# A change to a kernel

A Trainium2 kernel in raw Bass. Each change is traced through the code before it is run; then its result is given, and at the end why.

## The inputs

From the reference program:

~~~python
kernel_name = 'mk_gnn_resnorm_d4_gnn_r32_b4bd69'
~~~

The reference program's inputs, by name, type and shape:

~~~text
x: float32 [50000, 128]
src: int32 [50000]
dst: int32 [50000]
edge_attr_128: float32 [50000, 128]
edge_weight1: float32 [50000, 1]
L0_gnn_W: float32 [128, 128]
L0_gnn_b: float32 [128]
L0_gnn_ln_gamma: float32 [128]
L0_gnn_ln_beta: float32 [128]
L1_gnn_ln_in_g: float32 [128]
L1_gnn_ln_in_b: float32 [128]
L1_gnn_Wq: float32 [3, 128, 256]
L1_gnn_bq: float32 [3, 256]
L1_gnn_Wk: float32 [3, 128, 256]
L1_gnn_bk: float32 [3, 256]
L1_gnn_Wv: float32 [3, 128, 256]
L1_gnn_bv: float32 [3, 256]
L1_gnn_We: float32 [3, 1, 256]
L1_gnn_Wskip: float32 [3, 128, 128]
L1_gnn_bskip: float32 [3, 128]
L1_gnn_ln_g: float32 [3, 128]
L1_gnn_ln_b: float32 [3, 128]
L2_gnn_adj_norm_sp: float32 [1]
L2_gnn_W_l: float32 [128, 128]
L2_gnn_b_l: float32 [128]
L2_gnn_W_r: float32 [128, 128]
L2_gnn_gamma: float32 [128]
L2_gnn_beta: float32 [128]
L3_gnn_Wq: float32 [128, 128]
L3_gnn_bq: float32 [128]
L3_gnn_Wk: float32 [128, 128]
L3_gnn_bk: float32 [128]
L3_gnn_Wv: float32 [128, 128]
L3_gnn_bv: float32 [128]
L3_gnn_We: float32 [128, 128]
L3_gnn_Wskip: float32 [128, 128]
L3_gnn_bskip: float32 [128]
L3_gnn_Wbeta: float32 [384, 1]
L3_gnn_ln_gamma: float32 [128]
L3_gnn_ln_beta: float32 [128]
~~~

## The kernel

This version passes the check below. Parts that the changes do not touch are left out, as marked.

~~~python
from contextlib import ExitStack
import math
import concourse.bass as bass
import concourse.mybir as mybir
import numpy as np
F32 = mybir.dt.float32
BF16 = mybir.dt.bfloat16
F16 = mybir.dt.float16
I32 = mybir.dt.int32
ALU = mybir.AluOpType
ACT = mybir.ActivationFunctionType
AX = mybir.AxisListType
P = 128
D = 128
J = 7
U = 4
SCORE, SHARE = 2, 1
EAHEAD = 5
JN = 7
UB = 8
RING = 4
LEAD, DRAIN = 5, 3
AHEAD = 4
GROUPS = [(0, 4), (4, 7)]
NG = len(GROUPS)
FAR = float(1 << 20)
SMALL = 2.0 ** -70
LOW = -1.0e30
EPS = 1.0e-5
SRC, PLACE, SAME, END, WGT, NODE, OWN1, OWN2, MEAN, REAL = range(10)
FIELDS = 10
def padded(n):
    return -(-n // (P * JN * UB)) * P * JN * UB
def turns(eng, n, body, cut=None):
    cut = 1 if cut is None else min(cut, n - 1)
    body(0)
    if cut > 1:
        with eng.Fori(1, cut) as t:
            body(t)
    for t in range(max(cut, 1), n):
        body(t)
def wait(eng, sem, value, passed=None):
    if isinstance(value, int) and value <= 0:
        return
    eng.wait_ge(sem, value)
    if passed is not None and not isinstance(value, int):
        eng.sem_inc(passed, 1)
class Chain:
    def __init__(self, eng, sem, per=0):
        self.eng, self.sem, self.per, self.base, self.n = eng, sem, per, 0, 0
    def at(self, chunk):
        self.base, self.n = chunk * self.per, 0
    def __call__(self, ins):
        self.n += 1
        ins.then_inc(self.sem, 1)
        self.eng.wait_ge(self.sem, self.base + self.n)
    def end(self):
        assert self.n == self.per, (self.n, self.per)
class Span:
# ... lines 60 to 65 stand in the diff
    def __init__(self, nc, args, outs):
        self.nc = nc
        self.a = args
        self.out = outs
        self.NR = args["x"].shape[0]
        self.COLS = self.NR // P
        self.NB = self.COLS // J
# ... lines 73 to 79 stand in the diff
        handle = self.nc.alloc_semaphore(self.name(what))
        self.sems.append(handle)
        return handle
    def end_phase(self):
        self.nc.clear_and_free_semaphores(self.sems)
        self.nc.all_engine_barrier()
        self.sems = []
    def name(self, what):
        self.names += 1
        return f"{what}_{self.names}"
def rows(table, j=JN):
    n = table.shape[0] // P * P
    return table[0:n].rearrange("(p b j) d -> p b (j d)", p=P, j=j)
def wide(col, n):
    return col.to_broadcast([P, n])
class Chunk:
    def __init__(self, k, t, u, lag=0):
        self.t, self.u = t, u + lag
        self.n = t * UB + self.u
        self.there = not isinstance(t, int) or 0 <= self.n < k.NB
    def slot(self, ring):
        return self.u % ring
    def count(self, per, more):
        return self.n * per + more
    def use(self, ring):
        return self.t * (UB // ring) + self.u // ring
def column(k, t, u, lag, j):
    return Chunk(k, t, u, lag + j // J), j % J
class Steps:
    def __init__(self, eng, sem, passed, shared=False):
        self.passed = passed
        self.eng, self.sem, self.shared, self.per, self.chunk, self.n = eng, sem, shared, None, None, 0
    def at(self, chunk):
        if not self.shared and self.per is not None:
            self.eng.sem_inc(self.passed, 1)
            self.eng.sem_clear(self.sem)
        self.chunk, self.n = chunk, 0
    def put(self, *steps):
        steps[-1].then_inc(self.sem, 1)
        self.n += 1
    def land(self):
        wait(self.eng, self.sem, self.chunk.count(self.per, self.n) if self.shared and self.per is not None else self.n)
    def __call__(self, *independent):
        self.put(*independent)
        self.land()
    def before_form_without_wait(self, passed):
        if self.shared and not isinstance(self.chunk.t, int):
            self.eng.sem_inc(passed, 1)
    def end(self):
        assert self.per in (None, self.n)
        self.per = self.n
class Order:
    def __init__(self, eng, sems, passed):
        self.eng, self.sems, self.passed = eng, sems, passed
        self.count, self.now = [0] * len(sems), 0
    def begin(self, turn):
        self.now = turn % len(self.sems)
        if self.count[self.now]:
            self.eng.wait_ge(self.sems[self.now], self.count[self.now])
            self.eng.sem_inc(self.passed, 1)
            self.eng.sem_clear(self.sems[self.now])
        self.count[self.now] = 0
    def put(self, ins):
        ins.then_inc(self.sems[self.now], 1)
        self.count[self.now] += 1
        return self.now, self.count[self.now]
    def land(self, mark):
        self.eng.wait_ge(self.sems[mark[0]], mark[1])
def walk(k, eng, one, lead, drain, cut=None):
# ... lines 149 to 153 left out
    turns(eng, k.TN, body, cut)
    for u in range(UB, UB + drain):
        one(k.TN - 1, u)
# ... lines 157 to 248 left out
def setup(k):
    nc, A = k.nc, k.a
    NB, COLS, T = k.NB, k.COLS, k.T
    early = k.early
    with ExitStack() as c:
        sb = lambda n, s, d=F32: c.enter_context(nc.sbuf_tensor(k.name(n), s, d))
        ps = lambda n: c.enter_context(nc.psum_tensor(k.name(n), [P, 512], F32))
        sem = lambda n: k.semaphore(n)
# ... lines 257 to 260 left out
        a0, a1, count, before = cols("a0"), cols("a1"), cols("count"), cols("before")
# ... lines 262 to 265 left out
        info = sb("info", [P, COLS, 2], I32)
# ... lines 267 to 282 left out
        table = sb("table", [P, COLS])
# ... lines 284 to 300 left out
        with nc.Block(no_gpsimd_drain=True) as b:
            @b.sync
            def _(sp):
# ... lines 304 to 306 left out
                sp.dma_start(src_i[:], flat(A["src"])).then_inc(loaded, 16)
                sp.dma_start(w_in[:], A["weight"].rearrange("(p c) o -> p (c o)", p=P)).then_inc(loaded, 16)
                src = A["src"].rearrange("(p b j) -> p b j", p=P, j=J)
                def one(t, u):
                    if isinstance(t, int) and t == 0 and u == UB - 1:
                        with nc.allow_non_contiguous_dma(reason="columns of gains"):
                            for tile, ap in k.raw.loads:
                                sp.dma_start(tile, ap).then_inc(raw_in, 16)
                    ch = Chunk(early, t, u, EAHEAD)
                    if ch.there:
                        wait(sp, got_in[ch.slot(UB)], ch.use(UB) * 16 * J)
                        sp.dma_start(idx[:, ch.slot(UB), :], src[:, ch.n, :]).then_inc(idx_in[ch.slot(UB)], 16)
                    ch = Chunk(early, t, u)
                    if ch.there:
                        wait(sp, got_in[ch.slot(UB)], (ch.use(UB) + 1) * 16 * J)
                        sp.dma_start(rows(k.xsrc)[:, ch.n, :], got[:, ch.slot(UB)].rearrange("p j d -> p (j d)")).then_inc(put_out[ch.slot(UB)], 16)
                walk(early, sp, one, EAHEAD, 0)
                sp.wait_ge(raw_in, 16 * len(k.raw.loads))
                sp.wait_ge(made, 1)
                sp.dma_start(k.meta.rearrange("p b f j -> p (b f j)"),
                             rec[:].rearrange("p b f j -> p (b f j)")).then_inc(stored, 16)
                sp.dma_start(k.info.rearrange("(p c) f -> p (c f)", p=P), info[:].rearrange("p c f -> p (c f)")).then_inc(stored, 16)
                sp.dma_start(k.share.rearrange("(p c) f -> p (c f)", p=P), share[:]).then_inc(stored, 16)
                sp.dma_start(k.inner.rearrange("p b j -> p (b j)"), inner[:]).then_inc(stored, 16)
                sp.wait_ge(stored, 64)
                for u in range(UB):
                    sp.wait_ge(put_out[u], early.TN * 16)
            @b.gpsimd
            def _(pool):
                pool.memset(k.ident[:], 0.0).then_inc(pooled, 1)
                pool.memset(k.ones[:], 1.0).then_inc(pooled, 1)
                pool.memset(k.ones_bf[:], 1.0).then_inc(pooled, 1)
                pool.memset(k.root[:], -0.5).then_inc(pooled, 1)
                pool.memset(k.eps[:, 0:1], PieceNorm.LN_SCALE * EPS).then_inc(pooled, 1)
                pool.memset(k.eps[:, 1:2], PieceNorm.LN_SCALE * EPS / 4).then_inc(pooled, 1)
                pool.memset(upper[:], 1.0).then_inc(pooled, 1)
                pool.memset(lower[:], 1.0).then_inc(pooled, 1)
                pool.wait_ge(pooled, 8)
                pool.iota(slot_i[:], pattern=[[1, COLS]], base=0, channel_multiplier=COLS).then_inc(consts, 1)
                pool.affine_select(out=k.ident[:], in_=k.ident[:], compare_op=ALU.not_equal, fill=1.0, base=0,
                                   pattern=[[-1, P]], channel_multiplier=1).then_inc(consts, 1)
                pool.affine_select(out=upper[:], in_=upper[:], compare_op=ALU.is_gt, fill=0.0, base=0,
                                   pattern=[[1, P]], channel_multiplier=-1).then_inc(consts, 1)
                pool.affine_select(out=lower[:], in_=lower[:], compare_op=ALU.is_gt, fill=0.0, base=0,
                                   pattern=[[-1, P]], channel_multiplier=1).then_inc(consts, 1)
                pool.iota(iota_i[:], pattern=[[1, max(COLS, P)]], base=0, channel_multiplier=0).then_inc(consts, 1)
                def one(t, u):
                    ch, i = Chunk(early, t, u), u % UB
                    wait(pool, idx_in[i], (ch.use(UB) + 1) * 16, passed)
                    wait(pool, put_out[i], ch.use(UB) * 16, passed)
                    for j in range(J):
                        pool.indirect_dma_start(got[:, i, j, :], None, A["x"],
                                                bass.IndirectOffsetOnAxis(ap=idx[:, i, j : j + 1], axis=0)).then_inc(got_in[i], 16)
# ... lines 360 to 365 stand in the diff
                    ins = act.activation(end_t[0:n, i, :], part_ps[0:n, i * P : (i + 1) * P], ACT.Copy)
                ins.then_inc(end_copied, 1)
                act.wait_ge(end_copied, 1)
                for i in range(END_BLOCKS):
                    a, z = i * END_COLS, min((i + 1) * END_COLS, COLS)
                    for s in range(3):
                        act.dma_start(k.end_rows[a:z, s, :], end_t[0 : z - a, i, :]).then_inc(end_out, 16)
                act.wait_ge(rooting, 1)
                act.activation(guess[:], rad[:], ACT.Ln).then_inc(rooted, 1)
                act.wait_ge(rooted, 1)
                act.activation(guess[:], guess[:], ACT.Exp, scale=-0.5).then_inc(rooted, 1)
                act.wait_ge(end_out, 16 * 3 * END_BLOCKS)
            @b.vector
            def _(dve):
                step = Chain(dve, done)
                dve.wait_ge(loaded, 80)
                step(dve.tensor_copy(dst[:], dst_i[:]))
                step(dve.tensor_copy(nxt[:], nxt_i[:]))
                step(dve.tensor_copy(prv[:], prv_i[:]))
                step(dve.tensor_tensor(end[:], dst[:], nxt[:], ALU.not_equal))
                dve.nop().then_inc(ended, 1)
                step(dve.tensor_tensor(tmp[:], dst[:], prv[:], ALU.is_equal))
                step(dve.memset(tmp[:, 0:1], 0.0))
                step(dve.tensor_copy(field(recf, SAME), col(tmp)))
                step(dve.tensor_copy(field(recf, END), col(end)))
                step(dve.tensor_copy(field(rec, SRC), col(src_i)))
                step(dve.tensor_copy(field(recf, WGT), col(w_in)))
                step(dve.tensor_copy(k.head_node[:], dst_i[:, 0:1]))
                dve.wait_ge(consts, 5)
                step(dve.tensor_copy(k.spread[:], k.ident[:]))
                step(dve.memset(k.spread[0:1, 0:1], 0.0))
                step(dve.memset(k.spread[0:1, 1:P], -1.0))
                step(dve.tensor_copy(slot[:], slot_i[:]))
                step(dve.tensor_copy(iota[:], iota_i[:]))
                step(dve.tensor_copy(iota_h[:], iota[:]))
                step(dve.tensor_tensor(upto[:], slot[:], end[:], ALU.mult))
                step(dve.tensor_scalar(tmp[:], end[:], -FAR, FAR, ALU.mult, ALU.add))
                step(dve.tensor_tensor(a0[:], upto[:], tmp[:], ALU.add))
                v, o = a0, a1
                for b_ in range(k.BITS):
                    s = 1 << b_
                    step(dve.tensor_tensor(o[:, 0 : COLS - s], v[:, 0 : COLS - s], v[:, s:COLS], ALU.min))
                    step(dve.tensor_copy(o[:, COLS - s : COLS], v[:, COLS - s : COLS]))
                    v, o = o, v
                later = v
                step(dve.scalar_tensor_tensor(tmp[:], end[:], -1.0, upto[:], ALU.add, ALU.add))
                step(dve.memset(lo[:], 0.0))
                step(dve.tensor_tensor_scan(before[:], lo[:], tmp[:], -1.0, ALU.add, ALU.max))
                step(dve.tensor_scalar(head[:], dst[:], dst[:, 0:1], None, ALU.is_equal))
                step(dve.tensor_tensor(head[:], head[:], end[:], ALU.mult))
                step(dve.tensor_reduce(any_end[:], head[:], AX.X, ALU.add))
                step(dve.tensor_tensor(tmp[:], head[:], slot[:], ALU.mult))
# ... lines 418 to 514 left out
                step(dve.tensor_copy(table[:], table_ps[:, 0:COLS]))
# ... lines 516 to 522 left out
                step(dve.tensor_copy(info[:, :, 0], tmp[:]))
# ... lines 524 to 526 left out
                step(dve.tensor_copy(table[:], table_ps[:, 0:COLS]))
# ... lines 528 to 543 left out
                step(dve.tensor_copy(info[:].bitcast(F32)[:, :, 1], guess[:, 1, :]))
# ... lines 545 to 554 left out
            def _(pe):
# ... lines 556 to 572 left out
                def body(t):
                    for u in range(U):
                        blk = t * U + u
                        chunk(blk, u, isinstance(blk, int) and blk == 0, isinstance(blk, int) and blk == NB - 1)
# ... lines 577 to 587 left out
                for n, (give, take) in enumerate(((ends, alone), (alone, ends))):
# ... lines 589 to 592 left out
                    pe.matmul(part_ps[:, 0:COLS], take.hot_t[:, 0, :], table[:], start=True, stop=True)
                    pe.matmul(part2_ps[:, 0:COLS], take.hot_t[:, 1, :], table[:], start=True, stop=True).then_inc(told, 1)
class LogNorm:
    SETS = 1
    def __init__(self, k, c, i):
# ... lines 598 to 606 left out
        self.passed = k.semaphore(f"passed{i}")
        self.radicand, self.logged = k.semaphore(f"radicand{i}"), k.semaphore(f"logged{i}")
        self.guessed = k.semaphore(f"guessed{i}")
        self.rooted, self.applied = k.semaphore(f"rooted{i}"), k.semaphore(f"applied{i}")
# ... lines 611 to 650 left out
class PieceNorm:
    LN_SCALE = 2.0 ** (2.0 / 3.0)
    LIFT = 1.5 * 2.0 ** (1.0 / 3.0)
    def __init__(self, k, c, i, halved=False):
# ... lines 655 to 662 left out
        self.radicand, self.logged = k.semaphore(f"radicand{i}"), k.semaphore(f"logged{i}")
        self.guessed = k.semaphore(f"guessed{i}")
        self.rooted, self.applied = k.semaphore(f"rooted{i}"), k.semaphore(f"applied{i}")
# ... lines 666 to 705 left out
class LogNormTwice(LogNorm):
    SETS = 2
    def __init__(self, k, c, i):
        super().__init__(k, c, i)
        self.applied2 = k.semaphore("applied2")
# ... lines 711 to 715 left out
class Norm:
    def __init__(self, k, c, i):
# ... lines 718 to 723 left out
        self.passed = k.semaphore(f"passed{i}")
        self.radicand, self.powed = k.semaphore(f"radicand{i}"), k.semaphore(f"powed{i}")
        self.rooted, self.applied = k.semaphore(f"rooted{i}"), k.semaphore(f"applied{i}")
# ... lines 727 to 748 left out
class Flow:
    def __init__(self, k, c, n_in, n_out, n_src, fields=True):
        nc = self.nc = k.nc
        self.k, self.c = k, c
        sem = lambda n: k.semaphore(n)
# ... lines 754 to 789 left out
    def run(self, ins, gathers, outs, srcs, weights, dve_stages, act_stages, pool_stages, prep=False, pe_stages=(), sp_stages=(),
            begin=None, sp_end=None, sp_begin=None, pe_begin=None, sp_after=None, fetch=None, bring=None, cut=None):
# ... lines 792 to 800 left out
        with nc.Block(no_gpsimd_drain=True) as b:
            @b.sync
            def _(sp):
                def one(t, u):
                    c = chunk(t, u, LEAD)
                    if c.there:
# ... lines 807 to 812 left out
                        for tile, table in ins:
                            sp.dma_start(tile[:, c.slot(UB)].rearrange("p j d -> p (j d)"),
                                         rows(table)[:, c.n, :]).then_inc(self.loaded[c.slot(UB)], 16)
                    run_stages(sp, sp_stages, t, u)
                    if sp_after and isinstance(t, int) and t == 0 and u in sp_after:
                        sp_after[u](sp)
                    c = chunk(t, u, -DRAIN)
                    if c.there:
                        wait(sp, self.finished, c.count(1, 1), self.passed)
                        for i, table in enumerate(outs):
                            sp.dma_start(rows(table)[:, c.n, :],
# ... lines 824 to 826 left out
                walk(k, sp, one, LEAD, DRAIN, cut)
# ... lines 828 to 832 left out
            def _(pe):
# ... lines 834 to 869 left out
                walk(k, pe, one, LEAD, DRAIN, cut)
            @b.scalar
            def _(act):
# ... lines 873 to 899 left out
                walk(k, act, one, LEAD, DRAIN, cut)
            @b.gpsimd
            def _(pool):
                def gather(pool, c):
                    i = c.slot(UB)
                    wait(pool, self.rec_in[i], (c.use(UB) + 1) * 16, self.passed)
                    for j in range(J):
                        for tile, table, f in gathers:
                            pool.indirect_dma_start(tile[:, i, j, :], None, table,
                                                    bass.IndirectOffsetOnAxis(ap=self.rec[:, i, f, j : j + 1], axis=0)).then_inc(self.got[i], 16)
                stages = ([(AHEAD, fetch or gather)] if fetch or gathers else []) + list(pool_stages)
                walk(k, pool, lambda t, u: run_stages(pool, stages, t, u), LEAD, DRAIN, cut)
            @b.vector
            def _(dve):
                if begin:
                    begin(dve)
                steps = [Steps(dve, k.semaphore(f"done{i}"), self.passed) for i in range(len(dve_stages))]
# ... lines 917 to 923 left out
                walk(k, dve, one, LEAD, DRAIN, cut)
class RowNorm:
    def __init__(self, k, c, i, halved=False):
# ... lines 927 to 930 left out
        self.asked, self.rooted = k.semaphore(f"row_asked{i}"), k.semaphore(f"row_rooted{i}")
# ... lines 932 to 949 left out
        A = k.a
# ... lines 951 to 981 left out
class Prepare:
    def __init__(self, k, c, banks, rooms):
# ... lines 984 to 990 left out
        sem = lambda n: k.semaphore(n)
# ... lines 992 to 1084 left out
            step(dve.tensor_copy(self.sage_b[:, r, :], self.sage_b[:, 0, :]))
        dve.wait_ge(self.turned, 1)
        step(dve.tensor_copy(self.sage[:], self.sets[1][0][:, 0 : 2 * D]))
        dve.nop().then_inc(self.prepared, 1)
    def gates(self, dve, step):
        k, raw, tmp = self.k, self.k.raw, self.tmp
        wb, b4, full = raw.angle_gate, raw.angle_b, self.full
        heads = lambda ap, w: ap.rearrange("p (h w) -> p h w", h=H_A, w=w)
        kv, ee, _, own = angle_parts(raw.angle)
        step(dve.tensor_tensor(wb[:, 0, :], wb[:, 0, :], wb[:, 2, :], ALU.add))
        step(dve.tensor_tensor(wb[:, 1, :], wb[:, 1, :], wb[:, 2, :], ALU.subtract))
        def with_gate(out, v, n):
            step(dve.tensor_copy(out[:, :, 0:W_A], heads(v, W_A)))
            step(dve.tensor_tensor(tmp[0:n], v, wb[0:n, 0, :], ALU.mult))
            step(dve.tensor_reduce(out[:, :, W_A:V_A], heads(tmp[0:n], W_A), AX.X, ALU.add))
        with_gate(heads(kv[:, D:], V_A), raw.angle_v[:, 0, :], P)
        with_gate(heads(ee[:, D:], V_A), raw.angle_v[:, 1, :], P)
        step(dve.tensor_tensor(tmp[:], own[:, 0:D], wb[:, 1, :], ALU.mult))
        step(dve.tensor_reduce(own[:, D : D + 1], tmp[:], AX.X, ALU.add))
        step(dve.tensor_copy(full[:, 0 : 2 * D], b4[:, 0:2, :].rearrange("p s d -> p (s d)")))
        with_gate(heads(full[:, 2 * D :], V_A), b4[:, 2, :], 3)
        split_in_three(step, dve, full, self.rest_a, self.parts_a, self.angle_b[:, 0:QKV], k.ident)
        step(dve.tensor_copy(full[:, 0:D], b4[:, 3, :]))
        step(dve.tensor_tensor(tmp[0:3], b4[:, 3, :], wb[0:3, 1, :], ALU.mult))
        step(dve.tensor_reduce(full[:, D : D + 1], tmp[0:3], AX.X, ALU.add))
        part = slice(0, D + 1)
        split_in_three(step, dve, full[:, part], self.rest_a[:, part], self.parts_a[:, :, part], self.angle_b[:, QKV:], k.ident)
    def bring(self, sp):
        A = self.k.a
        for l, b in enumerate(self.rows):
            for i, n in enumerate(("bq", "bk", "bv")):
                sp.dma_start(b[:, 2 * i * D : 2 * (i + 1) * D], A["L1_gnn_" + n][l].unsqueeze(0)).then_inc(self.rows_in, 16)
            sp.dma_start(b[:, 6 * D : 8 * D], A["L1_gnn_We"][l]).then_inc(self.rows_in, 16)
            sp.dma_start(b[:, 8 * D : 9 * D], A["L1_gnn_bskip"][l].unsqueeze(0)).then_inc(self.rows_in, 16)
    def put_away(self, sp):
        k = self.k
        sp.wait_ge(self.prepared, 1)
        pairs = [(k.conv_w[l], self.w[:, l, :]) for l in range(k.L)] + [(k.conv_b[l], self.b[:, l, :]) for l in range(k.L)]
        pairs += [(k.sage_w, self.sage[:]), (k.sage_b, self.sage_b[:].rearrange("p r d -> p (r d)")),
                  (k.angle_w, k.raw.angle[:]), (k.angle_b, self.angle_b[:])]
        for table, tile in pairs:
            sp.dma_start(table, tile).then_inc(self.saved, 16)
        sp.wait_ge(self.saved, 16 * len(pairs))
CONV_W = 2 * X1 + 4 * D
def gcn(k):
    nc, A = k.nc, k.a
    bc = lambda n: A[n].partition_broadcast(P)
    with ExitStack() as c:
        sb = lambda n, s, d=F32: c.enter_context(nc.sbuf_tensor(k.name(n), s, d))
        sem = lambda n: k.semaphore(n)
        n = Flow(k, c, 1, 2, 1)
        first, second = LogNorm(k, c, 0), LogNormTwice(k, c, 1)
# ... lines 1137 to 1143 stand in the diff
        src_out = [sem(f"src_out{u}") for u in range(UB)]
# ... lines 1145 to 1164 stand in the diff
                pool.indirect_dma_start(own[:, i, j, :], None, A["x"], mine).then_inc(n.got[i], 16)
                if plain(c):
                    pool.indirect_dma_start(where[:, i, j, :], None, k.info.bitcast(F32), source).then_inc(n.got[i], 16)
                else:
                    pool.indirect_dma_start(both[:, i, j, :], None, k.x_info, source).then_inc(n.got[i], 16)
        def weigh(act, c):
            i = c.slot(UB)
            if plain(c):
                act.wait_ge(xs_in[i], (c.use(UB) + 1) * 16)
            n.wait_got(act, c)
            n.wait_rec(act, c)
            wait(act, edged, c.count(1, 2 - RING))
            wait(act, put_out[c.slot(RING)], c.use(RING) * 16)
            wait(act, n.turned, c.count(NG, (1 - RING) * NG))
            for j in range(J):
                act.activation(R(run, c)[:, j, :], xs[:, i, j, :], ACT.Copy, scale=where[:, i, j, 1:2])
                ins = act.activation(R(summed, c)[:, j, :], own[:, i, j, :], ACT.Copy, scale=n.field(c, OWN2)[:, j : j + 1])
            ins.then_inc(weighted, 1)
        def edges(dve, step, c):
            r = c.slot(RING)
            dve.wait_ge(weighted, c.count(1, 1))
            for j in range(J):
                prev = run[:, r, j - 1, :] if j else run[:, (r - 1) % RING, J - 1, :]
                step(dve.scalar_tensor_tensor(run[:, r, j, :], prev, n.field(c, SAME)[:, j : j + 1], run[:, r, j, :], ALU.mult, ALU.add))
            dve.nop().then_inc(edged, 1)
            step(*[dve.scalar_tensor_tensor(summed[:, r, j, :], run[:, r, j, :], n.field(c, OWN1)[:, j : j + 1], summed[:, r, j, :],
                                            ALU.mult, ALU.add) for j in range(J)])
            dve.nop().then_inc(n.prepped, 1)
        def keep(sp, c):
            wait(sp, edged, c.count(1, 1), n.passed)
            sp.dma_start(rows(k.runs)[:, c.n, :], R(run, c).rearrange("p j d -> p (j d)")).then_inc(put_out[c.slot(RING)], 16)
            with nc.allow_non_contiguous_dma(reason="one of two words"):
                sp.dma_start(k.meta[:, c.n, SRC, :], where[:, c.slot(UB), :, 0].bitcast(I32)).then_inc(src_out[c.slot(UB)], 16)
        def kept(sp):
            for u in range(RING):
                sp.wait_ge(put_out[u], k.NB // RING * 16)
            for u in range(UB):
                sp.wait_ge(src_out[u], k.TN * 16)
        def stats(dve, step, c):
            n.wait_z(dve, c)
            first.stats(dve, step, c, R(n.z, c))
        def residual(dve, step, c):
            v = R(y, c)
            dve.wait_ge(first.applied, c.count(1, 1))
            step(dve.tensor_tensor(v, v, every(k.ln_g), ALU.mult))
            step(dve.tensor_tensor(v, v, every(k.ln_b), ALU.add))
            step(dve.scalar_tensor_tensor(v, v, 0.0, own[:, c.slot(UB)], ALU.max, ALU.add))
            second.stats(dve, step, c, v)
        def apply_second(act, c):
            n.wait_stored(act, c)
            act.wait_ge(src_out[c.slot(UB)], (c.use(UB) + 1) * 16)
            second.apply(act, c, R(y, c), R(n.o[0], c))
            second.apply_twice(act, c, R(y, c), R(n.o[1], c))
        side = Prepare(k, c, [n.p_t[0][0], n.p_t[1][0], *n.p_m], [y, n.z, n.o[0]])
        def begin(dve):
            side.vector(dve)
            step = Chain(dve, begun)
            step(dve.memset(run[:, RING - 1, J - 1, :], 0.0))
            step(dve.memset(n.o[1][:, :, :, 0:1], 1.0))
# ... lines 1224 to 1230 stand in the diff
              [], prep=True, sp_stages=[(1, keep)], begin=begin, sp_end=kept,
              pe_begin=side.tensor, sp_after={-4: side.bring, UB - 1: side.put_away}, fetch=fetch, bring=bring, cut=cut)
        head, mine, hint, o, ot, z = [sb(x, s) for x, s in (("head", [P, D]), ("mine", [P, D]), ("hint", [P, 2]), ("o", [P, D]),
                                                             ("ot", [P, D]), ("z1", [P, D]))]
        norms = [RowNorm(k, c, i) for i in range(3)]
        cleared, fetched, joined, done, summed1 = [sem(x) for x in ("cleared", "fetched", "joined", "jdone", "summed1")]
        turned1, copied1, made1, ready, put = [sem(x) for x in ("turned1", "copied1", "made1", "ready", "put")]
        p_j, p_t, p_z = n.p_t[0][0], n.p_t[1][0], n.p_m[0]
        dinv = hint[:, 1:2]
        with nc.Block(no_gpsimd_drain=True) as b:
            @b.gpsimd
            def _(pool):
                pool.memset(head[:], 0.0).then_inc(cleared, 1)
                pool.wait_ge(cleared, 1)
                pool.indirect_dma_start(head[:], None, k.runs, bass.IndirectOffsetOnAxis(ap=k.join_row[:], axis=0),
                                        bounds_check=k.NR - 1, oob_is_err=False).then_inc(fetched, 16)
                pool.indirect_dma_start(mine[:], None, A["x"], bass.IndirectOffsetOnAxis(ap=k.head_node[:], axis=0)).then_inc(fetched, 16)
                pool.indirect_dma_start(hint[:].bitcast(I32), None, k.info, bass.IndirectOffsetOnAxis(ap=k.head_node[:], axis=0)).then_inc(fetched, 16)
                for norm in norms:
                    norm.root(pool)
                pool.wait_ge(ready, 1)
                for table, tile in ((k.res, z), (k.tab[1], o)):
                    pool.indirect_dma_start(table, bass.IndirectOffsetOnAxis(ap=k.join_row[:], axis=0), tile[:], None,
                                            bounds_check=k.NR - 1, oob_is_err=False).then_inc(put, 16)
                pool.wait_ge(put, 32)
            @b.tensor
            def _(pe):
                pe.matmul(p_j[:, 0:D], k.join_t[:], run[:, RING - 1, J - 1, :], start=True, stop=True).then_inc(joined, 1)
                pe.wait_ge(summed1, 1)
                pe.transpose(p_t[:, 0:D], o[:], k.ident[:]).then_inc(turned1, 1)
                pe.matmul(p_z[:, 0:D], k.ones_bf[:], k.b_rows[:, 0, :], start=True, stop=False)
                pe.wait_ge(copied1, 1)
                pe.matmul(p_z[:, 0:D], ot[:], k.w_skip[:], start=False, stop=True).then_inc(made1, 1)
            @b.scalar
            def _(act):
                act.wait_ge(turned1, 1)
                act.activation(ot[:], p_t[:, 0:D], ACT.Copy).then_inc(copied1, 1)
            @b.vector
            def _(dve):
                step = Chain(dve, done)
                dve.wait_ge(fetched, 48)
                step(dve.tensor_scalar(o[:], mine[:], dinv, None, ALU.mult))
                dve.wait_ge(joined, 1)
                step(dve.tensor_tensor(o[:], o[:], p_j[:, 0:D], ALU.add))
                step(dve.tensor_tensor(o[:], o[:], head[:], ALU.add))
                step(dve.tensor_scalar(o[:], o[:], dinv, None, ALU.mult))
                dve.nop().then_inc(summed1, 1)
                dve.wait_ge(made1, 1)
                norms[0].run(dve, step, p_z[:, 0:D], z[:])
                step(dve.tensor_tensor(z[:], z[:], k.ln_g[:], ALU.mult))
                step(dve.tensor_tensor(z[:], z[:], k.ln_b[:], ALU.add))
                step(dve.scalar_tensor_tensor(z[:], z[:], 0.0, mine[:], ALU.max, ALU.add))
# ... lines 1283 to 1289 left out
        self.A = sb("cA", [P, 2, H, J + 1])
# ... lines 1291 to 1354 left out
        sem(x) for x in ("rowed", "exped", "exp_in", "turned", "weighed", "untangled", "msummed", "mdone")]
# ... lines 1356 to 1412 left out
def conv(k, l, table, out):
# ... lines 1414 to 1417 left out
    with ExitStack() as c:
        tile = lambda n, s, d=F32: c.enter_context(nc.sbuf_tensor(k.name(n), s, d))
        sem = lambda n: k.semaphore(n)
# ... lines 1421 to 1499 left out
        of = mt
# ... lines 1501 to 1507 left out
        with nc.Block(no_gpsimd_drain=True) as b:
            @b.sync
            def _(sp):
# ... lines 1511 to 1514 left out
                def one(t, u):
# ... lines 1516 to 1523 left out
                    if c.there:
# ... lines 1525 to 1528 left out
                        for a, z_ in ((0, 2), (3, 6)):
                            sp.dma_start(xd[:, c.slot(UB), a:z_, :].rearrange("p j d -> p (j d)"),
                                         rows(table)[:, c.n, a * D : z_ * D]).then_inc(xd_in[c.slot(UB)], 16)
                    c = Chunk(k, t, u, 2)
                    if c.there:
                        wait(sp, turned, c.count(J, 1 + J), passed)
                        sp.dma_start(flat(own[:, c.slot(2)]), rows(table)[:, c.n, :]).then_inc(own_in[c.slot(2)], 16)
# ... lines 1536 to 1554 left out
            def _(pool):
                def one(t, u):
# ... lines 1557 to 1559 left out
                    for j in range(J):
# ... lines 1561 to 1565 left out
                        if shift and j == 6:
                            if isinstance(t, int) and t == 0 and u == 0:
# ... lines 1568 to 1570 left out
                        pool.indirect_dma_start(xs[:, i, j, 0:D], None, table,
                                                bass.IndirectOffsetOnAxis(ap=rec[:, i, SRC, j : j + 1], axis=0)).then_inc(got_in[i], 16)
                        if j in targets:
                            pool.indirect_dma_start(xd[:, i, j, :], None, table,
# ... lines 1575 to 1585 left out
                pool.indirect_dma_start(mine[:], None, table, row, bounds_check=k.NR - 1, oob_is_err=False).then_inc(fetched, 16)
# ... lines 1587 to 1740 left out
            def _(dve):
# ... lines 1742 to 1824 left out
                def one(t, u):
                    ahead, mid, c, c1, c2, c3, c4, c5 = [Chunk(k, t, u, lag) for lag in (SCORE, SHARE, 0, -1, -2, -3, -4, -5)]
                    early = Chunk(k, t, u, SCORE + 1)
# ... lines 1828 to 1830 left out
                    for j in range(J):
                        if mid.there and j in (0, 1, 4, 5, 6):
                            level(co.FIRST[j], mid)
                        if early.there and j in (2, 3, 4):
                            fill(j - 2, early)
# ... lines 1836 to 1892 left out
def sage(k):
    nc, A = k.nc, k.a
    table, out = k.tab[0], k.tab[1]
    with ExitStack() as c:
        sb = lambda n, s, d=F32: c.enter_context(nc.sbuf_tensor(k.name(n), s, d))
        sem = lambda n: k.semaphore(n)
# ... lines 1899 to 1964 left out
        def sums(pe, c):
            pe.wait_ge(both, c.count(1, 1))
            first = isinstance(c.n, int) and c.n == 0
            final = isinstance(c.n, int) and c.n == k.NB - 1
# ... lines 1969 to 1977 left out
        n.run([(own, table)], [(xs, table, SRC)], [out], lambda c: [R(mean, c), own[:, c.slot(UB)]], [wt[:, 0, :], wt[:, 1, :]],
# ... lines 1979 to 1991 left out
        with nc.Block(no_gpsimd_drain=True) as b:
            @b.gpsimd
            def _(pool):
# ... lines 1995 to 1999 left out
                pool.indirect_dma_start(mine[:], None, table, at_row, bounds_check=k.NR - 1, oob_is_err=False).then_inc(fetched, 16)
# ... lines 2001 to 2077 left out
def batch_norm(k):
    nc = k.nc
    with ExitStack() as c:
        sb = lambda n, s, d=F32: c.enter_context(nc.sbuf_tensor(k.name(n), s, d))
        sem = lambda n: k.semaphore(n)
# ... lines 2083 to 2098 left out
        block = lambda table, c: rows(table)[:, k.NB - 1 - c.n, :]
# ... lines 2100 to 2102 left out
        with nc.Block(no_gpsimd_drain=True) as b:
            @b.sync
            def _(sp):
                def one(t, u):
                    c = Chunk(k, t, u, LEAD)
# ... lines 2108 to 2120 left out
                walk(k, sp, one, LEAD, 2, 1)
# ... lines 2122 to 2173 left out
            def _(pool):
                last = bass.IndirectOffsetOnAxis(ap=k.last_place[:], axis=0)
                for i, table in enumerate((k.tab[1], k.tab[0])):
                    pool.indirect_dma_start(far[:, i, :], None, table, last).then_inc(far_in, 16)
# ... lines 2178 to 2218 left out
def angle(k):
    nc, A = k.nc, k.a
    H, W, V = H_A, W_A, V_A
    table = k.res
    with ExitStack() as c:
        sb = lambda n, s, d=F32: c.enter_context(nc.sbuf_tensor(k.name(n), s, d))
        sem = lambda n: k.semaphore(n)
# ... lines 2226 to 2264 left out
        with nc.Block(no_gpsimd_drain=True) as b:
            @b.sync
            def _(sp):
                def one(t, u):
# ... lines 2269 to 2274 left out
                    if c.there:
# ... lines 2276 to 2279 left out
                        sp.dma_start(flat(own[:, c.slot(UB)]), rows(table)[:, c.n, :]).then_inc(own_in[c.slot(UB)], 16)
# ... lines 2281 to 2291 left out
                for u in range(UB):
                    sp.wait_ge(kept[u], k.TN * 16)
            @b.gpsimd
            def _(pool):
                def one(t, u):
# ... lines 2297 to 2304 left out
                    for j in range(J):
                        if c.there:
                            wait(pool, turned, c.count(J, j + 1 - 2 * J), passed)
                            pool.indirect_dma_start(xs[:, r, j, :], None, table,
# ... lines 2309 to 2572 left out
        mt, zf, mf, of, gf = sb("mt", [P, D]), sb("zf", [P, D + 1]), sb("mf", [P, D]), sb("of", [P, D]), sb("gf", [P, 2])
        cleared, fetched = sem("cleared"), sem("fetched")
        with nc.Block(no_gpsimd_drain=True) as b:
            @b.gpsimd
            def _(pool):
# ... lines 2578 to 2582 left out
                pool.indirect_dma_start(mine[:], None, table, row, bounds_check=k.NR - 1, oob_is_err=False).then_inc(fetched, 16)
# ... lines 2584 to 2590 left out
            @b.scalar
            def _(act):
                merge[1](act)
            @b.vector
            def _(dve):
                merge[2](dve)
        f_turned, f_copied, f_made, f_out, f_low, f_exp, f_put, f_done = [
            sem(n) for n in ("f_turned", "f_copied", "f_made", "f_out", "f_low", "f_exp", "f_put", "f_done")]
        norms = [RowNorm(k, c, 0), RowNorm(k, c, 1, halved=True)]
        with nc.Block(no_gpsimd_drain=True) as b:
            @b.tensor
            def _(pe):
                pe.transpose(p_t[0][:, 0:D], mine[:], k.ident[:]).then_inc(f_turned, 1)
                pe.matmul(p_o[0][:, 0 : D + 1], k.ones_bf[:], b_own[:], start=True, stop=False)
                pe.wait_ge(f_copied, 1)
                pe.matmul(p_o[0][:, 0 : D + 1], mt[:], w_own[:], start=False, stop=True).then_inc(f_made, 1)
            @b.scalar
            def _(act):
                act.wait_ge(f_turned, 1)
                act.activation(mt[:], p_t[0][:, 0:D], ACT.Copy).then_inc(f_copied, 1)
                act.wait_ge(f_low, 1)
                act.activation(gf[:, 0:1], gf[:, 0:1], ACT.Exp, scale=-1.0).then_inc(f_exp, 1)
            @b.vector
            def _(dve):
                step = Chain(dve, f_done)
                step(dve.tensor_reduce(gf[:, 0:1], fix[:, :, W], AX.X, ALU.add))
                step(dve.tensor_copy(heads(mf[:], W), fix[:, :, 0:W]))
                dve.wait_ge(f_made, 1)
                step(dve.tensor_copy(zf[:], p_o[0][:, 0 : D + 1]))
                step(dve.tensor_scalar(gf[:, 0:1], gf[:, 0:1], zf[:, D : D + 1], -80.0, ALU.add, ALU.max))
                dve.nop().then_inc(f_low, 1)
                step(dve.tensor_tensor(zf[:, 0:D], zf[:, 0:D], mf[:], ALU.subtract))
                dve.wait_ge(f_exp, 1)
                step(dve.tensor_scalar(gf[:, 0:1], gf[:, 0:1], 1.0, None, ALU.add))
                step(dve.reciprocal(gf[:, 1:2], gf[:, 0:1]))
                step(dve.scalar_tensor_tensor(of[:], zf[:, 0:D], gf[:, 1:2], mf[:], ALU.mult, ALU.add))
                norms[0].run(dve, step, of[:], of[:])
                step(dve.tensor_tensor(of[:], of[:], k.ln_g[:], ALU.mult))
                step(dve.tensor_tensor(of[:], of[:], k.ln_b[:], ALU.add))
                step(dve.scalar_tensor_tensor(of[:], of[:], 0.0, mine[:], ALU.max, ALU.add))
                norms[1].run(dve, step, of[:], of[:])
                dve.nop().then_inc(f_out, 1)
            @b.gpsimd
            def _(pool):
                for norm_ in norms:
                    norm_.root(pool)
                pool.wait_ge(f_out, 1)
                pool.indirect_dma_start(k.out, bass.IndirectOffsetOnAxis(ap=k.head_out[:], axis=0), of[:], None,
                                        bounds_check=k.NR - 1, oob_is_err=False).then_inc(f_put, 16)
                pool.wait_ge(f_put, 16)
def build(nc, args, out, n_nodes):
    args["n_nodes"] = n_nodes
    k = Net(nc, args, out)
# ... lines 2644 to 2649 stand in the diff
    k.runs = dram("runs", [k.NR, D])
    k.states = dram("states", [k.NR, KEPT])
    k.info = dram("info", [k.NR, 2], I32)
    k.share = dram("share", [k.NR, 1])
    k.inner = dram("inner", [P, k.NB, J], I32)
    k.angles = dram("angles", [k.NR, KEPT_A])
    k.L = args["L1_gnn_Wq"].shape[0]
    k.conv_w = [dram(f"conv_w{l}", [P, CONV_W]) for l in range(k.L)]
    k.conv_b = [dram(f"conv_b{l}", [3, D], BF16) for l in range(k.L)]
    k.end_rows = dram("end_rows", [k.COLS, 3, P], BF16)
    k.sage_w, k.sage_b = dram("sage_w", [P, 2 * D]), dram("sage_b", [3, GROUPS[0][1] * D], BF16)
    k.angle_w, k.angle_b = dram("angle_w", [P, ANGLE_W]), dram("angle_b", [3, QKV + D + 1], BF16)
    k.meta = dram("meta", [P, k.NB, FIELDS, J], I32)
    with ExitStack() as c:
        sb = lambda n, s, d=F32: c.enter_context(nc.sbuf_tensor(k.name(n), s, d))
        k.ident, k.ones = sb("ident", [P, P]), sb("ones", [P, P])
        k.join, k.join_t, k.no_join = sb("join", [P, P]), sb("join_t", [P, P]), sb("no_join", [P, P])
        k.root, k.eps = sb("root", [P, 1]), sb("eps", [P, 2])
        k.last_place, k.bn_col = sb("last_place", [P, 1], I32), sb("bn_col", [P, 2])
        k.head_out = sb("head_out", [P, 1], I32)
        k.join_row, k.head_node, k.joined = sb("join_row", [P, 1], I32), sb("head_node", [P, 1], I32), sb("joined", [P, 1])
        k.b_rows = sb("b_rows", [3, GROUPS[0][1], D], BF16)
        k.ln_g, k.ln_b = sb("ln_g", [P, D]), sb("ln_b", [P, D])
        k.w_all = sb("w_all", [P, CONV_W])
        k.w_qk, k.w_own = k.w_all[:, 0 : 2 * X1], k.w_all[:, 2 * X1 : 2 * X1 + 2 * D]
        k.w_val = k.w_all[:, 2 * X1 + 2 * D : CONV_W].rearrange("p (h d) -> p h d", h=2)
        k.spread = sb("spread", [P, P])
        k.w_skip, k.b_skip = k.w_own[:, 0:D], k.w_val[0:3, 0, :]
        k.bn = k.w_qk[:, 0 : 2 * D].rearrange("p (a d) -> p a d", a=2)
        k.ones_bf = sb("ones_bf", [3, P], BF16)
        with ExitStack() as raw:
            k.raw = Raw(k, raw)
            setup(k)
            k.end_phase()
            gcn(k)
            k.end_phase()
        src, dst = k.tab[1], k.tab[0]
        for l in range(k.L):
            conv(k, l, src, dst)
            k.end_phase()
            src, dst = dst, src
        sage(k)
        k.end_phase()
        batch_norm(k)
        k.end_phase()
        angle(k)
        k.end_phase()
_ORDER = {"x": "x", "src": "src", "dst": "dst", "edge_attr_128": "edge", "edge_weight1": "weight"}
def kernel(**inputs):
    import concourse.bacc as _bacc
    from concourse.bass_utils import run_bass_kernel_spmd as _run
    nc = _bacc.Bacc("TRN2", target_bir_lowering=False, num_devices=1)
    n = inputs["x"].shape[0]
    nr = padded(n)
    def fill(a, rows_, value):
        return np.concatenate([a, np.full((rows_,) + a.shape[1:], value, a.dtype)])
    arrays, args = {}, {}
    for name, a in inputs.items():
        if name == "L2_gnn_adj_norm_sp":
            continue
        a = np.ascontiguousarray(a)
        if name in ("x", "edge_attr_128", "edge_weight1", "src"):
            a = fill(a, nr - n, 0)
        elif name == "dst":
            a = np.concatenate([np.full((1,), -1, a.dtype), a, np.full((nr - n,), n, a.dtype), np.full((1,), -1, a.dtype)])
        arrays[f"in_{name}"] = a
        args[_ORDER.get(name, name)] = nc.dram_tensor(f"in_{name}", a.shape, mybir.dt.from_np(a.dtype), kind="ExternalInput").ap()
    out = nc.dram_tensor("out_0", (nr, D), F32, kind="ExternalOutput").ap()
    build(nc, args, out, n)
    r = _run(nc, [arrays], core_ids=[0])
    return r.results[0]["out_0"][0:n]
~~~

## The check

Each version is built for the chip and then run in the instruction-level simulator with its race detector on. The run must end, and the outputs must be finite and agree with the reference within bounds. A version can fail by a data race, a semaphore race, a deadlock, NaN or inf, wrong values, a read of memory that it has not written, or a refusal by the build. The simulator fills memory that was never written with NaN and refuses most reads of bytes that still belong to an earlier tile. The race detector takes semaphore waits and drains, with what follows from them, as order. Queue order serves between TensorE's matmuls and transposes, except in the row-tile case below; on another engine it does not order a compute instruction's write after an earlier compute instruction's read, whatever the distance. It also counts as data races, when nothing orders them, two engines on one PSUM bank and 32-partition quadrant, reads included; two matmuls from different row tiles of one tiling mode into one bank and quadrant; and two Pool instructions in which different Q7 cores both read or both write the same 16 partitions, the cores being counted from each operand's start partition. A wait on an engine's compute instruction covers its earlier compute instructions. Most reads of SBUF or PSUM bytes last written under another tensor's name are refused, padding included.

## Change 1, to the kernel above

~~~diff
--- before.py
+++ after.py
@@ -60,6 +60,9 @@
     def __init__(self, blocks):
         self.TN, self.NB = blocks, blocks * UB
 PIECES = 32
+PLACES = 8
+def pieces(table, n):
+    return table.rearrange("(q r) d -> q r d", q=n)
 END_COLS = P // J * J
 END_BLOCKS = 4
 class Net:
@@ -73,7 +76,7 @@
         self.T = self.NB // U
         self.TN = self.COLS // (JN * UB)
         self.BITS = (self.COLS - 1).bit_length()
-        self.early = Span(max(1, min(self.TN * 5 // 7, self.TN - 1)))
+        self.early = Span(1)
         self.names = 0
         self.sems = []
     def semaphore(self, what):
@@ -360,6 +363,8 @@
                 walk(early, pool, one, 0, 0)
             @b.scalar
             def _(act):
+                for q in range(PIECES):
+                    act.dma_start(pieces(k.x_info, PIECES)[q, :, 0:D], pieces(A["x"], PIECES)[q]).then_inc(k.x_copied, 16)
                 act.wait_ge(end_turned, 1)
                 for i in range(END_BLOCKS):
                     n = min(END_COLS, COLS - i * END_COLS)
@@ -1137,7 +1142,7 @@
         own, = n.x
         both = sb("both", [P, UB, J, D + 2])
         xs, where = both[:, :, :, 0:D], both[:, :, :, D : D + 2]
-        xs_in, x_ready = [sem(f"xs_in{u}") for u in range(UB)], sem("x_ready")
+        xs_in = [sem(f"xs_in{u}") for u in range(UB)]
         run, summed, y = n.ring("run", RING), n.ring("summed", RING), n.ring("y", RING)
         weighted, edged, begun = sem("weighted"), sem("edged"), sem("begun")
         put_out = [sem(f"put_out{u}") for u in range(RING)]
@@ -1145,20 +1150,18 @@
         R = lambda t, c: t[:, c.slot(RING)]
         every = lambda g: g[:].unsqueeze(1).to_broadcast([P, JN, D])
         plain = lambda c: not isinstance(c.n, int) or c.n < k.early.NB
-        def pieces(table):
-            return table.rearrange("(q r) d -> q r d", q=PIECES)
         def bring(sp, c):
             if plain(c):
                 sp.dma_start(xs[:, c.slot(UB)], rows(k.xsrc)[:, c.n, :].rearrange("p (j d) -> p j d", j=J)).then_inc(xs_in[c.slot(UB)], 16)
-            if not isinstance(c.n, int) or c.n < PIECES:
-                sp.dma_start(pieces(k.x_info)[c.n, :, 0:D], pieces(A["x"])[c.n]).then_inc(x_ready, 16)
+            if isinstance(c.n, int) and c.n < PLACES:
                 with nc.allow_non_contiguous_dma(reason="two words beside each row"):
-                    sp.dma_start(pieces(k.x_info)[c.n, :, D : D + 2], pieces(k.info.bitcast(F32))[c.n]).then_inc(x_ready, 16)
+                    sp.dma_start(pieces(k.x_info, PLACES)[c.n, :, D : D + 2], pieces(k.info.bitcast(F32), PLACES)[c.n]).then_inc(k.x_placed, 16)
         def fetch(pool, c):
             i = c.slot(UB)
             wait(pool, n.rec_in[i], (c.use(UB) + 1) * 16, n.passed)
             if not plain(c) and c.n == k.early.NB:
-                pool.wait_ge(x_ready, PIECES * 32)
+                pool.wait_ge(k.x_copied, PIECES * 16)
+                pool.wait_ge(k.x_placed, PLACES * 16)
             for j in range(J):
                 mine = bass.IndirectOffsetOnAxis(ap=n.rec[:, i, NODE, j : j + 1], axis=0)
                 source = bass.IndirectOffsetOnAxis(ap=n.rec[:, i, SRC, j : j + 1], axis=0)
@@ -1224,7 +1227,7 @@
         n.z_free = first.applied
         n.finished = second.applied2
         n.n_got = 2
-        cut = max(1, min(k.early.TN, PIECES // UB) - (LEAD + UB - 1) // UB)
+        cut = 1
         n.run([], [], [k.res, k.tab[1]], lambda c: [R(summed, c)], [k.w_skip],
               [(3, edges), (0, stats), (-1, residual), (0, first.root), (-1, second.root)],
               [(4, weigh), (-2, apply_second), (0, first.log), (-1, second.log), (0, lambda act, c: first.apply(act, c, R(n.z, c), R(y, c)))],
@@ -2644,6 +2647,7 @@
     k.N = n_nodes
     dram = lambda n, s, d=F32: nc.dram_tensor(n, s, d, kind="Internal").ap()
     k.xsrc = dram("xsrc", [k.NR, D])
+    k.x_copied, k.x_placed = k.semaphore("x_copied"), k.semaphore("x_placed")
     k.x_info = dram("x_info", [k.NR, D + 2])
     k.tab = [dram("tab0", [k.NR, D]), dram("tab1", [k.NR, D])]
     k.res = dram("res", [k.NR, D])
~~~

### Trace

1. The diff, hunk by hunk.
 - Module level: adds `PLACES = 8` and a two-argument `pieces(table, n)`.
 - `Net`: `self.early` becomes `Span(1)`, so `early.TN` = 1 and `early.NB` = 8.
 - `setup`, scalar block: 32 DMAs from `A["x"]` into `k.x_info[:, 0:D]`, each adding 16 to `k.x_copied`.
 - `gcn`, tiles: the `x_ready` semaphore goes.
 - `gcn`, `bring`: only the two-word placement stays, in 8 DMAs on `k.x_placed`.
 - `gcn`, `fetch`: waits `k.x_copied` >= 512 and `k.x_placed` >= 128.
 - `gcn`, run: `cut = 1`.
 - `build`: `k.x_copied, k.x_placed = k.semaphore(...)`, created before `setup`.

2. `pieces`. `padded` makes NR a multiple of 128*7*8 = 7168, so both 32 and 8 divide it. At NR = 7168 a copy piece has 224 rows and a placement piece 896. The pattern "(q r) d -> q r d" with q=n splits evenly. Each copy writes 128 words into rows of 130 words, each row a contiguous run of 512 bytes. Both sides agree in shape, [r, 128]. Closed.

3. `Span(1)` in the setup walk. Does anything loop wrongly at TN = 1? `turns(eng, 1, body, None)` has cut = 1, runs `body(0)`, skips the `Fori`, and `range(1, 1)` is empty. In the sync `one`, chunks n = 0..7 are stored to `k.xsrc`; the final wait is `put_out[u]` >= 1*16, which the single store per slot meets. The pool trip with t=0 waits `put_out[i]` >= 0, which `wait` skips. The gathers of one slot add 7*16 = 112, and the store waits (0+1)*16*7 = 112. Closed.

4. `cut = 1` in `gcn`. `turns` then runs `body(0)` and unrolls every later t, so c.n is an integer everywhere and `plain(c)` is decided in Python as n < 8. Slots: chunk 7 uses `both` slot 7 and takes the plain path, waiting `xs_in[7]` >= 16; chunk 8 uses slot 0 and takes the `x_info` path. `bring` issues exactly one placement for n = 0..7, so 8*16 = 128 increments on `x_placed`, matching `PLACES * 16`. No trip count is short here. The fetch of chunk 8 comes at lag 4 and the SP's `bring` at LEAD 5, so chunks 0 to 7 are issued without waiting for chunk 8. Closed as to counts.

5. Who writes `x_info`, and is it ordered before its first read? Columns 0:D come from the scalar queue in `setup`, columns D:D+2 from SP in `gcn`, which reads `k.info` after `sp.wait_ge(stored, 64)` at the end of `setup`. The column sets are disjoint. The gather reads all 130 columns after the two waits, so the data depends wholly on the semaphores' meaning. The placement itself is ordered after the store of info. The copy is ordered only through `x_copied`.

6. The life of `x_copied`. `k.semaphore` runs
 `self.sems.append(handle)`
 and `Net.__init__` starts `self.sems = []`. The two new semaphores are created in `build` after `k = Net(...)` and before `setup(k)`, so they sit in the list of the first phase, together with those of `setup`. After `setup(k)`, `k.end_phase()` runs
 `self.nc.clear_and_free_semaphores(self.sems)`
 over this whole list. Question: are they excluded by any line? `end_phase` takes no argument and filters nothing; the list is emptied only afterwards. So both are cleared and freed at the end of the first phase, one phase before their wait.

7. Are the increments ordered with that clear? The scalar stream issues the 32 DMAs and goes on to `act.wait_ge(end_turned, 1)`, the `end_rows` stores, and `act.wait_ge(end_out, 16 * 3 * END_BLOCKS)`. No printed line of `setup` waits for `x_copied`; its only wait is in `fetch`. Could the later wait on `end_out` cover the copies because the DMAs share the scalar queue? The Trainium skill's page on DMA states that completion is not FIFO per issuing engine and that a later DMA's full count says nothing of an earlier one's other engines. So the 512 increments are not ordered with the clear. Barriers order engine instructions, not these scalar-queue copies in flight that no one waited for.

8. What follows in each schedule. If all copies land before the clear, `x_copied` goes from 512 to 0, nothing adds to it again, and `pool.wait_ge(k.x_copied, 512)` at chunk 8 is not met by its own increments. If some land after, the value is anything between 0 and 512. Either way the increments and the clear are unordered, and this arises at the end of `setup`, long before the fetch of chunk 8.

9. Freeing adds a second aspect. `gcn` allocates many semaphores through `k.semaphore` (`xs_in`, `put_out`, `src_out`, those of Flow and norms) after the handles have been returned. Numbers of `x_copied` and `x_placed` may then be given to another name, so late copy increments, and SP's `then_inc(k.x_placed, 16)`, could meet foreign waits. Which numbers the allocator hands out is not printed, but the sharing points to the same class: a wait that different increments can meet.

10. Other places, briefly. `x_placed` has no increments in `setup`, so its clear is harmless by itself; its count of 128 is sound unless its number is shared. The operands of the scalar DMAs are DRAM to DRAM without a cast, legal from that queue. No SBUF is added. The removed `x_ready` is referenced nowhere in the printed new lines.

11. Weighing. Two faults come from one cause: phase-owned semaphores used across a phase end. The unordered clear against the copies' increments is present on every schedule and is met first, at the end of `setup`. A hang at the wait for 512 comes later, in `gcn`, and would be the first symptom only if the clear were not reported. The forecast is a semaphore race, with deadlock the next likely.

Verdict before the run: it fails with a semaphore race (chance of passing: 4 in 100).

### Result

The version failed with a semaphore race.

~~~text
SemaphoreRace: Pool (I-2686) clears semaphore 100:x_copied_1 from 512 to 0 but is not ordered after these increments of it, which may then land after it:
  Activation (I-330) (incremented it to 16)
  Activation (I-331) (incremented it to 32)
  Activation (I-332) (incremented it to 48)
  Activation (I-333) (incremented it to 64)
  Activation (I-334) (incremented it to 80)
  Activation (I-335) (incremented it to 96)
  Activation (I-336) (incremented it to 112)
  Activation (I-337) (incremented it to 128)
~~~

## Trying a fix

Steps 6 and 7: semaphore 100, `x_copied_1`, is cleared by Pool (I-2686); Activation I-330 to I-337 are the first eight listed copies. Both semaphores must outlive `setup`, yet be cleared after `gcn`'s waits: allocate them outside `k.sems`, then add them for the second phase.

~~~diff
--- before.py
+++ after.py
@@ -2648,5 +2648,5 @@
     dram = lambda n, s, d=F32: nc.dram_tensor(n, s, d, kind="Internal").ap()
     k.xsrc = dram("xsrc", [k.NR, D])
-    k.x_copied, k.x_placed = k.semaphore("x_copied"), k.semaphore("x_placed")
+    k.x_copied, k.x_placed = nc.alloc_semaphore(k.name("x_copied")), nc.alloc_semaphore(k.name("x_placed"))
     k.x_info = dram("x_info", [k.NR, D + 2])
     k.tab = [dram("tab0", [k.NR, D]), dram("tab1", [k.NR, D])]
@@ -2686,4 +2686,5 @@
             setup(k)
             k.end_phase()
+            k.sems += [k.x_copied, k.x_placed]
             gcn(k)
             k.end_phase()
~~~

The first phase end no longer touches either semaphore, and the second clears them after Pool has waited for 512 and 128 at chunk 8, so every increment precedes its clear. `gcn` now holds one semaphore more than with `x_ready`, whose total is not printed. The fully unrolled `gcn` has not yet been run and could hide a second fault, likely a small risk. Chance of passing: 83 in 100.

The patched version passed the check.

The pass confirms that both semaphores now live until the phase of their waits, and that the copies' increments are ordered before the second clear; the patched version was not run on a chip. The patch cures the fault and gives up nothing of the change. One place remains: with `NB` = 8 no chunk 8 exists, so `fetch` never waits and the second clear would be unordered too.

## Why change 1 failed

An increment must be ordered with a clear of its semaphore; the rule comes from the check. Before the change `x_ready` was made, filled and waited for inside `gcn`, so one phase owned it.

A chip would be harmed by the code as written: what has landed of the 512 by the clear is wiped, so the wait in `fetch` would likely hang if chunk 8 exists, or be met through a reused number (not run).

The trace in hindsight. The forecast was right. Steps 6 and 7 decided it and hold. Step 1 is inexact where it says that in `bring` only the two-word placement stays: the load of `k.xsrc` rows under `if plain(c)` stays too, as step 4 assumes. The failing run settles that the clear is reported before any hang, and the patched version's pass bears out the counts of 32*16 = 512 and 8*16 = 128. Step 9 rests on a guess about which freed numbers are handed out again, and it says so; no run shows it. Step 4 rests partly on the left-out lines of `walk`, which likely start the early chunks.

To carry over. When a change moves a semaphore's increments into an earlier phase than its wait, check which phase's list owns the handle and whether that phase's end clears it before the wait.
